# A change to a kernel

A Trainium2 kernel in raw Bass for eight cores. Each change is traced through the code before it is run; then its result is given, and at the end why.

## The inputs

From the reference program:

~~~python
kernel_name = 'mk_prb_d1_jaxref_4096_8c814d'
def setup_inputs(seed: int = 0):
    np.random.seed(seed)
    _w = jnp.asarray
    def _L0_attn_setup():
        import jax, jax.numpy as jnp
        import numpy as np
        BH = 32
        BW = 32
        key = jax.random.key(seed)
        k1, k2, k3, k4 = jax.random.split(key, 4)
        B, S, K, N = (2, 2048, 4096, 4096)
        data = jax.random.normal(k1, (B, S, K), dtype=jnp.float32)
        weight = jax.random.normal(k2, (N, K), dtype=jnp.float32) * 0.02
        bias = jax.random.normal(k3, (N,), dtype=jnp.float32) * 0.02
        Nb, Kb = (N // BH, K // BW)
        block_on = jax.random.uniform(k4, (Nb, Kb)) < 0.3
        mask = jnp.repeat(jnp.repeat(block_on, BH, axis=0), BW, axis=1).astype(jnp.int32)
        return {'data': data, 'mask': mask, 'weight': weight, 'bias': bias}
    _L0_attn_in = _L0_attn_setup()
    def _L0_ffn_setup():
        import jax, jax.numpy as jnp
        import numpy as np
        import math
        E, DK, R = (8, 32, 16)
        SCALING = 16.0 / 16.0
        key = jax.random.key(seed)
        ks = jax.random.split(key, 7)
        Bt, S, Din, Dout = (4, 2048, 4096, 4096)
        x = jax.random.normal(ks[0], (Bt, S, Din), jnp.float32)
        W = jax.random.normal(ks[1], (Dout, Din), jnp.float32) * 0.02
        b = jnp.zeros((Dout,), jnp.float32)
        Wq = jax.random.normal(ks[2], (E * DK, Din), jnp.float32) * 0.02
        Wk = jax.random.normal(ks[3], (E * DK, Din), jnp.float32) * 0.02
        A = jax.random.normal(ks[4], (E, R, Din), jnp.float32) * 0.02
        Bm = jax.random.normal(ks[5], (E, Dout, R), jnp.float32) * 0.02
        return {'x': x, 'W': W, 'b': b, 'Wq': Wq, 'Wk': Wk, 'A': A, 'Bm': Bm}
    _L0_ffn_in = _L0_ffn_setup()
    _d = {
        "L0_attn_data": _L0_attn_in["data"],
        "L0_attn_mask": _L0_attn_in["mask"],
        "L0_attn_weight": _L0_attn_in["weight"],
        "L0_attn_bias": _L0_attn_in["bias"],
        "L0_ffn_W": _L0_ffn_in["W"],
        "L0_ffn_b": _L0_ffn_in["b"],
        "L0_ffn_Wq": _L0_ffn_in["Wq"],
        "L0_ffn_Wk": _L0_ffn_in["Wk"],
        "L0_ffn_A": _L0_ffn_in["A"],
        "L0_ffn_Bm": _L0_ffn_in["Bm"],
    }
    _x0 = _d["L0_attn_data"]
    _d["L0_attn_data"] = jax.random.normal(jax.random.fold_in(jax.random.key(seed), 1), (8, 2048, 4096), dtype=_x0.dtype)
    del _x0
    return _d
~~~

## The kernel

This version passes the check below.

~~~python
import numpy as np
import ml_dtypes
from contextlib import ExitStack
import concourse.bass as bass
import concourse.mybir as mybir
from concourse.bass_utils import run_bass_kernel_spmd
F32 = mybir.dt.float32
BF16 = mybir.dt.bfloat16
I32 = mybir.dt.int32
AF = mybir.ActivationFunctionType
ALU = mybir.AluOpType
AX = mybir.AxisListType
NCORE = 8
T = 2048
D = 4096
NT = 16
NSUB = 64
NCH = 8
NJ = 16
NSTG = 5
NLENT = 16
RING = 20
EPS = 1e-5
ISQ32 = float(1.0 / np.sqrt(32.0))
NTILE = NCH * NT
FIRST = 7
ENTER = (0, 1, 2, 4)
HEAD = len(ENTER)
STATS = (4,) + (2,) * 15
POOLED = (2,) * 4 + (3,) * 12
MASKS = (0, 0, 0, 0, 0, 0, 2, 2, 2, 2, 2, 2, 2, 2, 0, 0)
H_OUT = {9: 0, 13: 1}
def scored_at(r):
    return {4: (0,), 5: (1, 2), 6: (3, 4)}.get(r, (r - 2,) if r >= 7 else ())
def stats_done(r):
    return sum(STATS[:r + 1])
def act_stats(r):
    return sum(8 - 2 * n for n in STATS[:r])
def applied(s):
    ti, k = divmod(s, 4)
    n = POOLED[ti]
    if k < n:
        return "g_app", sum(POOLED[:ti]) + k + 1
    return "a_app", 4 * ti - sum(POOLED[:ti]) + k - n + 1
def lent_tile(slot):
    return NT - 1 - (slot - NSTG) // 2
def staging_plan():
    slot_of, use_of, wait_for = {}, {}, {}
    last = [(-1 - i, None) for i in range(NSTG + NLENT)][::-1]
    uses = [0] * (NSTG + NLENT)
    count = 0
    def put(piece, sem, value, tile=NT):
        nonlocal count
        open_to = [b for b in range(NSTG + NLENT) if b < NSTG or tile < lent_tile(b)
                   or (piece[0] == "x" and tile == lent_tile(b))]
        b = min(open_to, key=lambda i: last[i][0])
        uses[b] += 1
        slot_of[piece], use_of[piece], wait_for[piece] = b, uses[b], last[b][1]
        last[b] = (count, (sem, value))
        count += 1
    m = 0
    for ti in range(NT):
        for s in range(4 * ti, 4 * ti + 4):
            put(("x", s), *applied(s), ti)
        for _ in range(MASKS[ti]):
            put(("m", 0, m), "v_mask", m + 1, ti)
            m += 1
    for c in range(NCH):
        if c:
            for j in range(NJ):
                put(("m", c, j), "v_mask", 16 * c + j + 1)
        for j in range(NJ):
            put(("w", c, j), "v_mix", 16 * c + j + 1)
            put(("W", c, j), "v_mix", 16 * c + j + 1)
    return slot_of, use_of, wait_for
SLOT, USE, FREED = staging_plan()
def in_own_tile(r):
    return [s for s in range(4 * r, 4 * r + 4)
            if SLOT["x", s] >= NSTG and lent_tile(SLOT["x", s]) == r]
def pieces_at(sigma):
    return {7: range(0, 4), 8: range(4, 7), 9: range(7, 10), 10: range(10, 13),
            11: range(13, 16)}.get(sigma, ())
def blocks_step(c):
    return 14 if c == 0 else 13
def groups_at(step):
    c, sigma = divmod(step, 16)
    out = []
    if sigma <= 5 and 1 <= c < NCH:
        out.append((c, sigma + 2))
    if 0 <= sigma - blocks_step(c) <= 1 and c + 1 < NCH:
        out.append((c + 1, sigma - blocks_step(c)))
    return out
def build_nc():
    nc = bass.Bass("TRN2", target_bir_lowering=False)
    xs_d = nc.dram_tensor("xs", [NSUB, 128, 1024], F32, kind="ExternalInput").ap()
    xr_d = nc.dram_tensor("xr", [NCH, NT, 128, 512], F32, kind="ExternalInput").ap()
    mask_d = nc.dram_tensor("mask", [NCH, NJ, 128, 1024], I32, kind="ExternalInput").ap()
    wa_d = nc.dram_tensor("wa", [NCH, NJ, 128, 1024], F32, kind="ExternalInput").ap()
    wf_d = nc.dram_tensor("wf", [NCH, NJ, 128, 1024], F32, kind="ExternalInput").ap()
    wqk_d = nc.dram_tensor("wqk", [8, 128, 2048], F32, kind="ExternalInput").ap()
    wh_d = nc.dram_tensor("wh", [2, 128, 2048], F32, kind="ExternalInput").ap()
    BmT_d = nc.dram_tensor("BmT", [NCH, 128, 512], F32, kind="ExternalInput").ap()
    biasA_d = nc.dram_tensor("biasA", [NCH, 512], F32, kind="ExternalInput").ap()
    biasB_d = nc.dram_tensor("biasB", [NCH, 512], F32, kind="ExternalInput").ap()
    bd_d = nc.dram_tensor("bd", [128, 128], BF16, kind="ExternalInput").ap()
    idb_d = nc.dram_tensor("idb", [128, 128], BF16, kind="ExternalInput").ap()
    qm_d = nc.dram_tensor("qm", [128, 128], F32, kind="ExternalInput").ap()
    out_d = nc.dram_tensor("out", [NCH, NT, 128, 512], F32, kind="ExternalOutput").ap()
    XN = nc.alloc_sbuf_tensor("XN", [128, NJ * T], F32)
    WH = nc.alloc_sbuf_tensor("WH", [128, T], BF16)
    WR = nc.alloc_sbuf_tensor("WR", [128, RING * 1024], BF16)
    STG = nc.alloc_sbuf_tensor("STG", [128, NSTG * 1024], F32)
    R2 = nc.alloc_sbuf_tensor("R2", [128, 3072], F32)
    bd_sb = nc.alloc_sbuf_tensor("bd_sb", [128, 128], BF16)
    idb_sb = nc.alloc_sbuf_tensor("idb_sb", [128, 128], BF16)
    qm_sb = nc.alloc_sbuf_tensor("qm_sb", [128, 128], F32)
    BME = nc.alloc_sbuf_tensor("BME", [128, 512], BF16)
    MS = nc.alloc_sbuf_tensor("MS", [128, 256], BF16)
    SMALL = nc.alloc_sbuf_tensor("SMALL", [128, 148], F32)
    PS = nc.alloc_psum_tensor("PS", [128, 4096], F32)
    xn_words = XN.ap().rearrange("p (t j k) -> p t j k", t=NT, j=NJ)
    xn = XN.ap().bitcast(BF16).rearrange("p (t j k two) -> p t j two k", t=NT, j=NJ, two=2)
    wc = WR.ap().rearrange("p (u two n) -> p u two n", two=2, n=512)
    wh = WR.ap()[:, 16 * 1024:20 * 1024].rearrange("p (q n) -> p q n", n=128)
    def stage(piece):
        b = SLOT[piece]
        if b < NSTG:
            return STG.ap()[:, b * 1024:(b + 1) * 1024]
        at = lent_tile(b) * 2048 + (b - NSTG) % 2 * 1024
        return XN.ap()[:, at:at + 1024]
    def xb(s):
        b = s % 4
        return R2.ap()[:, b * 512:(b + 1) * 512]
    def q_sb(ti):
        return R2.ap()[:, 2048 + (ti % 2) * 256:2048 + (ti % 2) * 256 + 256]
    prod = R2.ap()[:, 2560:2816]
    sc = R2.ap()[:, 2816:2944]
    ex = R2.ap()[:, 2944:3072]
    wexp = R2.ap()[:, 0:1024].bitcast(BF16)
    def xres(j):
        return R2.ap()[:, (j % 3) * 512:(j % 3) * 512 + 512]
    def bias_c(c):
        return R2.ap()[:, 1536 + (c % 2) * 512:1536 + (c % 2) * 512 + 512]
    def bmt_c(c):
        return R2.ap()[:, 2560 + (c % 2) * 256:2560 + (c % 2) * 256 + 256].bitcast(BF16)
    def small(at, n):
        return SMALL.ap()[:, at:at + n]
    def bnst(k):
        return small(12 * k if k < 2 else 120 + 12 * (k - 2), 12)
    def stt(r):
        return small(24 + 8 * (r % 2), 8)
    def m2p(n):
        return small(144, n)
    m2s = small(42, 4)
    var_t = small(46, 4)
    sd_t = small(114, 4)
    def rstd_t(r):
        return small(50 + 8 * (r % 2), 4)
    def nmr_t(r):
        return small(54 + 8 * (r % 2), 4)
    mx_t = small(66, 16)
    z_t = small(82, 16)
    zr_t = small(98, 16)
    def bank(b):
        return PS.ap()[:, b * 512:(b + 1) * 512]
    def st_ps(r):
        return bank(6 + r % 2)[:, 0:8]
    def pairs2(ap):
        return ap.rearrange("p (s two) -> p two s", two=2)
    junk = WH.ap()[:, 1024:2048]
    def bme(c):
        return BME.ap()[:, (c % 2) * 256:(c % 2) * 256 + 256]
    es = ExitStack()
    S = {}
    for name in (
        ["c_qm", "c_ld"] + ["st%d" % i for i in range(NSTG + NLENT)]
        + ["qw%d" % i for i in range(8)] + ["hw%d" % i for i in range(2)]
        + ["xr%d" % i for i in range(3)] + ["ot%d" % i for i in range(3)]
        + ["bi0", "bi1", "bt0", "bt1"]
        + ["v_bs", "v_bn", "v_x", "v_var", "v_rc", "v_rs", "v_pr", "v_post", "v_mask", "v_bme",
           "v_mul", "v_mix", "v_sm", "v_sub", "v_wx", "v_wh", "v_ev"]
        + ["a_st", "a_m2", "a_sq", "a_app", "a_q", "a_h", "a_exp"]
        + ["p_m", "p_gen", "p_last", "p_h", "p_bd", "p_tr", "p_free", "p_acc"]
        + ["g_m2", "g_e2", "g_app", "g_xb"]
    ):
        S[name] = es.enter_context(nc.semaphore(name))
    first_sem = min(h.num for h in S.values())
    assert max(h.num for h in S.values()) == first_sem + len(S) - 1
    with nc.Block() as blk:
        @blk.sync
        def _(sync):
            sync.sem_clear(range(first_sem, first_sem + len(S)))
    with nc.Block() as blk:
        @blk.sync
        def _(sync):
            def load(piece, src):
                if FREED[piece]:
                    sync.wait_ge(S[FREED[piece][0]], FREED[piece][1])
                sync.dma_start(stage(piece), src).then_inc(S["st%d" % SLOT[piece]], 16)
            m = 0
            for ti in range(NT):
                for s in range(4 * ti, 4 * ti + 4):
                    load(("x", s), xs_d[s])
                if ti == 3:
                    sync.dma_start(bd_sb.ap(), bd_d).then_inc(S["c_ld"], 16)
                    sync.dma_start(idb_sb.ap(), idb_d).then_inc(S["c_ld"], 16)
                for _ in range(MASKS[ti]):
                    load(("m", 0, m), mask_d[0, m].bitcast(F32))
                    m += 1
            for c in range(NCH):
                if c:
                    for j in range(NJ):
                        load(("m", c, j), mask_d[c, j].bitcast(F32))
                for j in range(NJ):
                    load(("w", c, j), wa_d[c, j])
                    load(("W", c, j), wf_d[c, j])
        @blk.gpsimd
        def _(g):
            def qk_load(i):
                g.dma_start(WR.ap()[:, i * 2048:(i + 1) * 2048], wqk_d[i])\
                    .then_inc(S["qw%d" % i], 16)
            def wh_load(i):
                g.dma_start(WR.ap()[:, (8 + i) * 2048:(9 + i) * 2048], wh_d[i])\
                    .then_inc(S["hw%d" % i], 16)
            def squares(r):
                g.wait_ge(S["v_bn"], stats_done(r))
                n = STATS[r]
                mean, var = pairs2(stt(r))[:, 0, 0:n], pairs2(stt(r))[:, 1, 0:n]
                g.tensor_tensor(m2p(n), mean, mean, op=ALU.mult).then_inc(S["g_m2"], 1)
                g.wait_ge(S["g_m2"], r + 1)
                g.tensor_tensor(var, var, m2p(n), op=ALU.add).then_inc(S["g_e2"], 1)
            def normalise(r):
                for k in range(POOLED[r]):
                    s = 4 * r + k
                    if k == 0:
                        g.wait_ge(S["v_rs"], r + 1)
                    if s >= 4:
                        g.wait_ge(S["v_x"], s - 3)
                    g.tensor_scalar(xb(s).bitcast(BF16), stage(("x", s)), rstd_t(r)[:, k:k + 1],
                                    nmr_t(r)[:, k:k + 1], op0=ALU.mult, op1=ALU.add)\
                        .then_inc(S["g_app"], 1)
            def bias_load(c):
                src_a = bass.AP(biasA_d.tensor, biasA_d.offset + c * 512, [[0, 128], [1, 512]])
                src_b = bass.AP(biasB_d.tensor, biasB_d.offset + c * 512, [[0, 128], [1, 512]])
                g.dma_start(bias_c(c), src_a).then_inc(S["bi%d" % (c % 2)], 16)
                g.wait_ge(S["bi%d" % (c % 2)], 32 * (c // 2) + 16)
                g.dma_start(bias_c(c), src_b, accum_op=ALU.add).then_inc(S["bi%d" % (c % 2)], 16)
            def bmt_load(c):
                g.dma_start(bmt_c(c), BmT_d[c]).then_inc(S["bt%d" % (c % 2)], 16)
            for r in range(NT):
                squares(r)
                if r < HEAD:
                    qk_load(2 * r)
                    qk_load(2 * r + 1)
                normalise(r)
                if r == HEAD:
                    wh_load(0)
                    wh_load(1)
            g.wait_ge(S["v_x"], NSUB)
            bias_load(0)
            g.wait_ge(S["v_post"], NT)
            bmt_load(0)
            g.wait_ge(S["v_wx"], 1)
            bias_load(1)
            bmt_load(1)
            for j in range(NTILE):
                c = j // NT
                if j % NT == 4 and c >= 1 and c + 1 < NCH:
                    g.wait_ge(S["g_xb"], NT * c)
                    bias_load(c + 1)
                    g.wait_ge(S["p_acc"], NT * c)
                    bmt_load(c + 1)
                g.wait_ge(S["bi%d" % (c % 2)], 32 * (c // 2) + 32)
                g.wait_ge(S["xr%d" % (j % 3)], 16 * (j // 3 + 1))
                g.tensor_tensor(xres(j), xres(j), bias_c(c), op=ALU.add)\
                    .then_inc(S["g_xb"], 1)
        @blk.scalar
        def _(a):
            a.dma_start(qm_sb.ap(), qm_d).then_inc(S["c_qm"], 16)
            def own_stats(r, pieces):
                if r >= 2:
                    a.wait_ge(S["p_m"], r - 1)
                for k in pieces:
                    s = 4 * r + k
                    n = act_stats(r) + 2 * (k - STATS[r])
                    a.wait_ge(S["st%d" % SLOT["x", s]], 16 * USE["x", s])
                    if n:
                        a.wait_ge(S["a_st"], n)
                    a.activation(junk, stage(("x", s)), AF.Identity, bias=0.0,
                                 scale=1.0 / 1024.0, accum_out=stt(r)[:, 2 * k:2 * k + 1])\
                        .then_inc(S["a_st"], 1)
                    a.wait_ge(S["a_st"], n + 1)
                    a.activation(junk, stage(("x", s)), AF.Square, bias=0.0,
                                 scale=1.0 / 32.0, accum_out=stt(r)[:, 2 * k + 1:2 * k + 2])\
                        .then_inc(S["a_st"], 1)
            def normalise(r):
                a.wait_ge(S["v_rs"], r + 1)
                for k in range(POOLED[r], 4):
                    s = 4 * r + k
                    if s >= 4:
                        a.wait_ge(S["v_x"], s - 3)
                    a.activation(xb(s).bitcast(BF16), stage(("x", s)), AF.Identity,
                                 bias=nmr_t(r)[:, k:k + 1], scale=rstd_t(r)[:, k:k + 1])\
                        .then_inc(S["a_app"], 1)
            def scores_q(ti):
                if ti < NT - 1:
                    a.wait_ge(S["p_gen"], ti + 1)
                else:
                    a.wait_ge(S["p_last"], 4)
                if ti >= 2:
                    a.wait_ge(S["v_post"], ti - 1)
                a.activation(q_sb(ti), bank(ti % 5)[:, 0:256], AF.Identity, bias=0.0,
                             scale=ISQ32).then_inc(S["a_q"], 1)
            def h_out(gi):
                a.wait_ge(S["p_h"], gi + 1)
                a.activation(WH.ap()[:, gi * 512:(gi + 1) * 512], bank(5), AF.Identity, bias=0.0,
                             scale=1.0).then_inc(S["a_h"], 1)
            a.wait_ge(S["c_qm"], 16)
            a.activation(sd_t, qm_sb.ap()[:, 0:4], AF.Sqrt, bias=0.0, scale=1.0)\
                .then_inc(S["a_sq"], 1)
            for r in range(NT):
                if r not in (1, 5):
                    own_stats(r, range(STATS[r], 4))
                if r == 0:
                    own_stats(1, (2,))
                a.wait_ge(S["p_m"], r + 1)
                a.activation(m2s, pairs2(st_ps(r))[:, 0, :], AF.Square).then_inc(S["a_m2"], 1)
                a.wait_ge(S["v_var"], r + 1)
                a.activation(sd_t, var_t, AF.Sqrt, bias=0.0, scale=1.0).then_inc(S["a_sq"], 1)
                if r == 0:
                    own_stats(1, (3,))
                if r == 4:
                    own_stats(5, (2, 3))
                normalise(r)
                for ti in scored_at(r):
                    scores_q(ti)
                if r in H_OUT:
                    h_out(H_OUT[r])
            h_out(2)
            for ti in range(14, NT):
                scores_q(ti)
            h_out(3)
            a.wait_ge(S["v_sub"], 1)
            a.activation(ex, sc, AF.Exp, bias=0.0, scale=1.0).then_inc(S["a_exp"], 1)
            def res_load(j):
                a.dma_start(xres(j), xr_d[j // NT, j % NT]).then_inc(S["xr%d" % (j % 3)], 16)
            a.wait_ge(S["p_tr"], 2)
            for j in range(3):
                res_load(j)
            for j in range(NTILE):
                a.wait_ge(S["v_ev"], j + 1)
                a.dma_start(out_d[j // NT, j % NT], xres(j)).then_inc(S["ot%d" % (j % 3)], 16)
                if 1 <= j and j + 2 < NTILE:
                    a.wait_ge(S["ot%d" % ((j - 1) % 3)], 16 * ((j - 1) // 3 + 1))
                    res_load(j + 2)
            for b in range(3):
                a.wait_ge(S["ot%d" % b], 16 * len(range(b, NTILE, 3)))
        @blk.vector
        def _(v):
            def moments(r):
                before = stats_done(r) - STATS[r]
                pieces = range(STATS[r])
                for k in pieces:
                    s = 4 * r + k
                    v.wait_ge(S["st%d" % SLOT["x", s]], 16 * USE["x", s])
                    if r >= 1:
                        v.wait_ge(S["v_bn"], before - max(0, STATS[r - 1] - k - 1))
                    x = stage(("x", s))
                    v.bn_stats(bnst(k)[:, 0:6], x[:, 0:512]).then_inc(S["v_bs"], 1)
                    v.bn_stats(bnst(k)[:, 6:12], x[:, 512:1024]).then_inc(S["v_bs"], 1)
                if r >= 2:
                    v.wait_ge(S["p_m"], r - 1)
                for k in pieces:
                    v.wait_ge(S["v_bs"], 2 * before + 2 * k + 2)
                    v.bn_aggr(stt(r)[:, 2 * k:2 * k + 2], bnst(k)).then_inc(S["v_bn"], 1)
            def factors(r):
                v.wait_ge(S["a_m2"], r + 1)
                v.scalar_tensor_tensor(var_t, pairs2(st_ps(r))[:, 1, :], EPS, m2s,
                                       op0=ALU.add, op1=ALU.subtract).then_inc(S["v_var"], 1)
                v.wait_ge(S["a_sq"], r + 2)
                v.reciprocal(rstd_t(r), sd_t).then_inc(S["v_rc"], 1)
                v.wait_ge(S["v_rc"], r + 1)
                v.scalar_tensor_tensor(nmr_t(r), pairs2(st_ps(r))[:, 0, :], -1.0, rstd_t(r),
                                       op0=ALU.mult, op1=ALU.mult).then_inc(S["v_rs"], 1)
            def turn(r):
                for s in in_own_tile(r):
                    v.wait_ge(S[applied(s)[0]], applied(s)[1])
                for k in range(4):
                    s = 4 * r + k
                    v.wait_ge(S[applied(s)[0]], applied(s)[1])
                    v.transpose(xn_words[:, r, :, k * 32:(k + 1) * 32],
                                xb(s).rearrange("p (j i) -> p j i", i=32))\
                        .then_inc(S["v_x"], 1)
            def scores(ti):
                v.wait_ge(S["a_q"], ti + 1)
                if ti >= 1:
                    v.wait_ge(S["v_post"], ti)
                v.tensor_tensor(prod, bank(ti % 5)[:, 256:512], q_sb(ti), op=ALU.mult)\
                    .then_inc(S["v_pr"], 1)
                v.wait_ge(S["v_pr"], ti + 1)
                v.tensor_reduce(sc[:, 8 * ti:8 * ti + 8],
                                prod.rearrange("p (e d) -> p e d", d=32),
                                axis=AX.X, op=ALU.add).then_inc(S["v_post"], 1)
            def mask_sum(c, j):
                v.wait_ge(S["st%d" % SLOT["m", c, j]], 16 * USE["m", c, j])
                if c >= 1:
                    v.wait_ge(S["p_bd"], c)
                with nc.allow_low_precision(reason="sums of 64 zeros and ones are exact in bf16"):
                    v.tensor_reduce(MS.ap()[:, j * 16:(j + 1) * 16],
                                    stage(("m", c, j)).bitcast(I32)
                                    .rearrange("p (b r) -> p b r", r=64),
                                    axis=AX.X, op=ALU.add).then_inc(S["v_mask"], 1)
            def blocks_on(c):
                v.wait_ge(S["p_bd"], c + 1)
                if c >= 2:
                    v.wait_ge(S["v_mul"], 16 * (c - 1))
                v.tensor_scalar(bme(c), bank(7)[:, 256:512], 0.0, None, op0=ALU.is_gt)\
                    .then_inc(S["v_bme"], 1)
            def mix(c, j):
                u = 16 * c + j
                v.wait_ge(S["st%d" % SLOT["w", c, j]], 16 * USE["w", c, j])
                w4 = stage(("w", c, j)).rearrange("p (two b r) -> p two b r", two=2, r=32)
                blk_on = bme(c)[:, 16 * j:16 * j + 16]
                v.wait_ge(S["v_bme"], c + 1)
                v.tensor_tensor(
                    w4, w4,
                    bass.AP(blk_on.tensor, blk_on.offset,
                            [list(blk_on.ap[0]), [0, 2], [1, 16], [0, 32]]),
                    op=ALU.mult).then_inc(S["v_mul"], 1)
                v.wait_ge(S["st%d" % SLOT["W", c, j]], 16 * USE["W", c, j])
                if u < NJ:
                    v.wait_ge(S["p_last"], u // 4 + 1)
                elif u < RING:
                    v.wait_ge(S["p_h"], 4)
                else:
                    v.wait_ge(S["p_free"], (u - RING) // 2 + 1)
                v.wait_ge(S["v_mul"], u + 1)
                v.tensor_tensor(WR.ap()[:, (u % RING) * 1024:(u % RING + 1) * 1024],
                                stage(("w", c, j)), stage(("W", c, j)), op=ALU.add)\
                    .then_inc(S["v_mix"], 1)
            def evac(j):
                v.wait_ge(S["p_acc"], j + 1)
                v.wait_ge(S["g_xb"], j + 1)
                v.tensor_tensor(xres(j), bank(j % 7), xres(j), op=ALU.add)\
                    .then_inc(S["v_ev"], 1)
            m = 0
            for r in range(NT):
                moments(r)
                if r > HEAD:
                    turn(r - 1)
                for ti in scored_at(r - 1):
                    scores(ti)
                if r >= 1:
                    for _ in range(MASKS[r - 1]):
                        mask_sum(0, m)
                        m += 1
                factors(r)
                if r < HEAD:
                    turn(r)
            for j in range(m, NJ):
                mask_sum(0, j)
            blocks_on(0)
            turn(NT - 1)
            scores(13)
            mix(0, 0)
            mix(0, 1)
            mix(0, 2)
            scores(14)
            mix(0, 3)
            scores(15)
            sc3 = sc.rearrange("p (t e) -> p t e", e=8)
            ex3 = ex.rearrange("p (t e) -> p t e", e=8)
            v.wait_ge(S["v_post"], NT)
            v.tensor_reduce(mx_t, sc3, axis=AX.X, op=ALU.max).then_inc(S["v_sm"], 1)
            v.wait_ge(S["v_sm"], 1)
            v.tensor_tensor(sc3, sc3, mx_t.broadcast_to((128, 16, 8)), op=ALU.subtract)\
                .then_inc(S["v_sub"], 1)
            mix(0, 4)
            v.wait_ge(S["a_exp"], 1)
            v.tensor_reduce(z_t, ex3, axis=AX.X, op=ALU.add).then_inc(S["v_sm"], 1)
            v.wait_ge(S["v_sm"], 2)
            v.reciprocal(zr_t, z_t).then_inc(S["v_sm"], 1)
            v.wait_ge(S["v_sm"], 3)
            ex_b = bass.AP(ex.tensor, ex.offset, [list(ex.ap[0]), [8, 16], [1, 8], [0, 16]])
            zr_b = bass.AP(zr_t.tensor, zr_t.offset,
                           [list(zr_t.ap[0]), [1, 16], [0, 8], [0, 16]])
            v.tensor_tensor(wexp.rearrange("p (t e r) -> p t e r", t=16, e=8), ex_b, zr_b,
                            op=ALU.mult).then_inc(S["v_wx"], 1)
            for j in range(5, NJ):
                mix(0, j)
                if j in (11, 13):
                    half = 0 if j == 11 else 1
                    v.wait_ge(S["p_tr"], half + 1)
                    v.wait_ge(S["a_h"], 4)
                    hs = WH.ap()[:, half * 1024:(half + 1) * 1024]
                    v.tensor_tensor(hs, hs, bank(7).bitcast(BF16), op=ALU.mult)\
                        .then_inc(S["v_wh"], 1)
            for j in range(FIRST):
                evac(j)
                mask_sum(1, 2 * j)
                mask_sum(1, 2 * j + 1)
            mask_sum(1, 14)
            mask_sum(1, 15)
            for step in range(FIRST, NTILE + 7):
                if step - 7 >= FIRST:
                    evac(step - 7)
                c, sigma = divmod(step, 16)
                if c + 1 < NCH:
                    if c >= 1:
                        for j in pieces_at(sigma):
                            mask_sum(c + 1, j)
                    if sigma == blocks_step(c):
                        blocks_on(c + 1)
                for cc, gi in groups_at(step):
                    mix(cc, 2 * gi)
                    mix(cc, 2 * gi + 1)
        @blk.tensor
        def _(t):
            def join_stats(r):
                if STATS[r] < 4:
                    t.wait_ge(S["a_st"], act_stats(r + 1))
                if r >= 2:
                    t.wait_ge(S["v_rs"], r - 1)
                t.wait_ge(S["g_e2"], r + 1)
                t.matmul(st_ps(r), qm_sb.ap(), stt(r), start=True, stop=True)\
                    .then_inc(S["p_m"], 1)
            def gen(ti, first, last):
                if first == 0:
                    t.wait_ge(S["v_x"], 4 * ti + 4)
                    if ti >= 5:
                        t.wait_ge(S["v_post"], ti - 4)
                for i in range(first, last):
                    if ti == 0:
                        t.wait_ge(S["qw%d" % i], 16)
                    for j in (2 * i, 2 * i + 1):
                        for two in range(2):
                            mm = t.matmul(bank(ti % 5), xn[:, ti, j, two, :], wc[:, j, two, :],
                                          start=(j == 0 and two == 0),
                                          stop=(j == 15 and two == 1))
                    if ti == NT - 1 and i % 2 == 1:
                        mm.then_inc(S["p_last"], 1)
                    elif ti < NT - 1 and i == 7:
                        mm.then_inc(S["p_gen"], 1)
            def gen_h(q):
                gi, part = divmod(q, 4)
                if q == 0:
                    t.wait_ge(S["hw0"], 16)
                    t.wait_ge(S["hw1"], 16)
                if part == 0:
                    t.wait_ge(S["v_x"], 16 * gi + 16)
                    if gi >= 1:
                        t.wait_ge(S["a_h"], gi)
                for i in range(8 * part, 8 * part + 8):
                    mm = t.matmul(bank(5).rearrange("p (t k) -> p t k", t=4), wh[:, i, :],
                                  xn[:, 4 * gi:4 * gi + 4, i // 2, i % 2, :],
                                  start=(i == 0), stop=(i == 31))
                if part == 3:
                    mm.then_inc(S["p_h"], 1)
            def blocks(c):
                t.wait_ge(S["v_mask"], 16 * (c + 1))
                if c >= 1:
                    t.wait_ge(S["v_bme"], c)
                    t.wait_ge(S["v_wh"], 2)
                t.matmul(bank(7)[:, 256:512], bd_sb.ap(), MS.ap(), start=True, stop=True)\
                    .then_inc(S["p_bd"], 1)
            def turn_w(half):
                t.wait_ge(S["v_wx"], 1)
                if half == 0:
                    t.wait_ge(S["v_bme"], 1)
                else:
                    t.wait_ge(S["v_wh"], 1)
                for i in range(8):
                    ti = half * 8 + i
                    mm = t.transpose(bank(7).bitcast(BF16)[:, i * 128:(i + 1) * 128],
                                     wexp[:, ti * 128:(ti + 1) * 128], idb_sb.ap())
                mm.then_inc(S["p_tr"], 1)
            def main(j, u, two):
                ti = j % NT
                return t.matmul(bank(j % 7), xn[:, ti, u % NJ, two, :],
                                wc[:, u % RING, two, :],
                                start=(u % NJ == 0 and two == 0), stop=False)
            def low_rank(j):
                c, ti = divmod(j, NT)
                if ti == 0:
                    t.wait_ge(S["bt%d" % (c % 2)], 16 * (c // 2 + 1))
                if j == 0:
                    t.wait_ge(S["v_wh"], 2)
                t.matmul(bank(j % 7), WH.ap()[:, ti * 128:(ti + 1) * 128], bmt_c(c),
                         start=False, stop=True).then_inc(S["p_acc"], 1)
            t.wait_ge(S["c_qm"], 16)
            for i in range(8):
                for ti in range(HEAD):
                    if i == ENTER[ti]:
                        join_stats(ti)
                if i == 5:
                    join_stats(HEAD)
                for ti in range(HEAD):
                    if i == 7 and ti == 2:
                        join_stats(HEAD + 1)
                    if i >= ENTER[ti]:
                        gen(ti, 0 if i == ENTER[ti] else i, i + 1)
            for ti in range(HEAD, NT):
                if HEAD < ti < NT - 1:
                    join_stats(ti + 1)
                if ti == 13:
                    t.wait_ge(S["c_ld"], 32)
                    blocks(0)
                gen(ti, 0, 8)
                gen_h(ti - HEAD)
            for q in range(NT - HEAD, NT):
                gen_h(q)
            t.wait_ge(S["v_post"], NT)
            t.wait_ge(S["v_rs"], NT)
            for u in range(12):
                t.wait_ge(S["v_mix"], u + 1)
                for two in range(2):
                    for j in range(FIRST):
                        if u == 0 and two == 0 and j == 5:
                            t.wait_ge(S["a_h"], 4)
                        main(j, u, two)
                if u == 7:
                    turn_w(0)
                if u == 10:
                    turn_w(1)
            for j in range(FIRST):
                for u in range(12, NJ):
                    if j == 0:
                        t.wait_ge(S["v_mix"], u + 1)
                    for two in range(2):
                        main(j, u, two)
                low_rank(j)
            for step in range(FIRST, NTILE + 7):
                if step // 16 + 1 < NCH and step % 16 == blocks_step(step // 16):
                    blocks(step // 16 + 1)
                for gi in range(7, -1, -1):
                    j = step - gi
                    if not FIRST <= j < NTILE:
                        continue
                    c = j // NT
                    if gi == 0:
                        t.wait_ge(S["v_ev"], j - 6)
                    if j % NT == 0:
                        t.wait_ge(S["v_mix"], 16 * c + 2 * gi + 2)
                    for u in (16 * c + 2 * gi, 16 * c + 2 * gi + 1):
                        for two in range(2):
                            mm = main(j, u, two)
                    if j % NT == NT - 1:
                        mm.then_inc(S["p_free"], 1)
                    if gi == 7:
                        low_rank(j)
    es.close()
    return nc
def kernel(L0_attn_data, L0_attn_mask, L0_attn_weight, L0_attn_bias,
           L0_ffn_W, L0_ffn_b, L0_ffn_Wq, L0_ffn_Wk, L0_ffn_A, L0_ffn_Bm):
    x_full = np.asarray(L0_attn_data, np.float32).reshape(NCORE, T, D)
    mask = np.asarray(L0_attn_mask, np.int32)
    w = np.asarray(L0_attn_weight, np.float32)
    W = np.asarray(L0_ffn_W, np.float32)
    def weights(m):
        return np.ascontiguousarray(
            m.reshape(8, 512, 4, 16, 32, 2).transpose(0, 3, 2, 4, 5, 1)).reshape(8, 16, 128, 1024)
    mask_l = np.ascontiguousarray(
        mask.reshape(8, 16, 32, 4, 16, 32, 2).transpose(0, 4, 3, 5, 1, 6, 2)
    ).reshape(8, 16, 128, 1024)
    qk = np.concatenate([np.asarray(L0_ffn_Wq, np.float32),
                         np.asarray(L0_ffn_Wk, np.float32)], axis=0)
    wqk_l = np.ascontiguousarray(
        qk.reshape(512, 4, 8, 2, 32, 2).transpose(2, 1, 4, 3, 5, 0)).reshape(8, 128, 2048)
    wh_l = np.ascontiguousarray(
        np.asarray(L0_ffn_A, np.float32).reshape(128, 4, 2, 8, 32, 2)
        .transpose(2, 1, 4, 3, 5, 0)).reshape(2, 128, 2048)
    BmT = np.asarray(L0_ffn_Bm, np.float32).transpose(0, 2, 1).reshape(128, 8, 512)
    BmT_l = np.ascontiguousarray(BmT.transpose(1, 0, 2))
    biasA = np.asarray(L0_attn_bias, np.float32).reshape(8, 512)
    biasB = np.asarray(L0_ffn_b, np.float32).reshape(8, 512)
    p = np.arange(128)
    bd = (p[:, None] // 16 == p[None, :] // 16).astype(ml_dtypes.bfloat16)
    idb = np.eye(128).astype(ml_dtypes.bfloat16)
    qm = np.where(p[:, None] % 32 == p[None, :] % 32, 0.25, 0.0).astype(np.float32)
    nc = build_nc()
    shared = dict(mask=mask_l, wa=weights(w), wf=weights(W), wqk=wqk_l, wh=wh_l, BmT=BmT_l,
                  biasA=biasA, biasB=biasB, bd=bd, idb=idb, qm=qm)
    in_maps = []
    for c in range(NCORE):
        xc = x_full[c]
        in_maps.append(dict(
            xs=np.ascontiguousarray(
                xc.reshape(64, 32, 4, 1024).transpose(0, 2, 1, 3)).reshape(64, 128, 1024),
            xr=np.ascontiguousarray(xc.reshape(16, 128, 8, 512).transpose(2, 0, 1, 3)),
            **shared))
    res = run_bass_kernel_spmd(nc, in_maps, core_ids=list(range(NCORE)))
    out = np.stack([np.asarray(res.results[c]["out"]).transpose(1, 2, 0, 3).reshape(T, D)
                    for c in range(NCORE)], axis=0)
    return out.reshape(8, 2048, 4096)
~~~

## The check

Each version is built for the chip and then run in the instruction-level simulator with its race detector on. The run must end, and the outputs must be finite and agree with the reference within bounds. A version can fail by a data race, a semaphore race, a deadlock, NaN or inf, wrong values, a read of memory that it has not written, or a refusal by the build. The simulator fills memory that was never written with NaN and refuses most reads of bytes that still belong to an earlier tile. The race detector takes semaphore waits and drains, with what follows from them, as order. Queue order serves between TensorE's matmuls and transposes, except in the row-tile case below; on another engine it does not order a compute instruction's write after an earlier compute instruction's read, whatever the distance. It also counts as data races, when nothing orders them, two engines on one PSUM bank and 32-partition quadrant, reads included; two matmuls from different row tiles of one tiling mode into one bank and quadrant; and two Pool instructions in which different Q7 cores both read or both write the same 16 partitions, the cores being counted from each operand's start partition. A wait on an engine's compute instruction covers its earlier compute instructions. Most reads of SBUF or PSUM bytes last written under another tensor's name are refused, padding included.

## Change 1, to the kernel above

~~~diff
--- before.py
+++ after.py
@@ -26,6 +26,8 @@
 FIRST = 7
 ENTER = (0, 1, 2, 4)
 HEAD = len(ENTER)
+ASIDE = 2
+REUSE = {("w", 0, 1): ("w", 0, 0), ("W", 0, 1): ("W", 0, 0)}
 STATS = (4,) + (2,) * 15
 POOLED = (2,) * 4 + (3,) * 12
 MASKS = (0, 0, 0, 0, 0, 0, 2, 2, 2, 2, 2, 2, 2, 2, 0, 0)
@@ -53,7 +55,9 @@
         nonlocal count
         open_to = [b for b in range(NSTG + NLENT) if b < NSTG or tile < lent_tile(b)
                    or (piece[0] == "x" and tile == lent_tile(b))]
-        b = min(open_to, key=lambda i: last[i][0])
+        if piece in (("x", 62), ("x", 63)):
+            open_to.remove(3)
+        b = slot_of[REUSE[piece]] if piece in REUSE else min(open_to, key=lambda i: last[i][0])
         uses[b] += 1
         slot_of[piece], use_of[piece], wait_for[piece] = b, uses[b], last[b][1]
         last[b] = (count, (sem, value))
@@ -163,6 +167,8 @@
     zr_t = small(98, 16)
     def bank(b):
         return PS.ap()[:, b * 512:(b + 1) * 512]
+    def aside(j):
+        return WH.ap()[:, 1024:2048] if j == 0 else R2.ap()[:, 0:512].bitcast(BF16)
     def st_ps(r):
         return bank(6 + r % 2)[:, 0:8]
     def pairs2(ap):
@@ -179,7 +185,7 @@
         + ["bi0", "bi1", "bt0", "bt1"]
         + ["v_bs", "v_bn", "v_x", "v_var", "v_rc", "v_rs", "v_pr", "v_post", "v_mask", "v_bme",
            "v_mul", "v_mix", "v_sm", "v_sub", "v_wx", "v_wh", "v_ev"]
-        + ["a_st", "a_m2", "a_sq", "a_app", "a_q", "a_h", "a_exp"]
+        + ["a_st", "a_m2", "a_sq", "a_app", "a_q", "a_by", "a_h", "a_exp"]
         + ["p_m", "p_gen", "p_last", "p_h", "p_bd", "p_tr", "p_free", "p_acc"]
         + ["g_m2", "g_e2", "g_app", "g_xb"]
     ):
@@ -311,6 +317,11 @@
                     a.wait_ge(S["v_post"], ti - 1)
                 a.activation(q_sb(ti), bank(ti % 5)[:, 0:256], AF.Identity, bias=0.0,
                              scale=ISQ32).then_inc(S["a_q"], 1)
+            def put_by(j):
+                a.wait_ge(S["v_mix"], j + 1)
+                a.wait_ge(S["p_last"], 1)
+                a.activation(WR.ap()[:, j * 1024:(j + 1) * 1024], aside(j), AF.Identity, bias=0.0,
+                             scale=1.0).then_inc(S["a_by"], 1)
             def h_out(gi):
                 a.wait_ge(S["p_h"], gi + 1)
                 a.activation(WH.ap()[:, gi * 512:(gi + 1) * 512], bank(5), AF.Identity, bias=0.0,
@@ -336,9 +347,11 @@
                     scores_q(ti)
                 if r in H_OUT:
                     h_out(H_OUT[r])
+            scores_q(14)
+            for j in range(ASIDE):
+                put_by(j)
             h_out(2)
-            for ti in range(14, NT):
-                scores_q(ti)
+            scores_q(15)
             h_out(3)
             a.wait_ge(S["v_sub"], 1)
             a.activation(ex, sc, AF.Exp, bias=0.0, scale=1.0).then_inc(S["a_exp"], 1)
@@ -416,8 +429,7 @@
                     v.wait_ge(S["v_mul"], 16 * (c - 1))
                 v.tensor_scalar(bme(c), bank(7)[:, 256:512], 0.0, None, op0=ALU.is_gt)\
                     .then_inc(S["v_bme"], 1)
-            def mix(c, j):
-                u = 16 * c + j
+            def gate(c, j):
                 v.wait_ge(S["st%d" % SLOT["w", c, j]], 16 * USE["w", c, j])
                 w4 = stage(("w", c, j)).rearrange("p (two b r) -> p two b r", two=2, r=32)
                 blk_on = bme(c)[:, 16 * j:16 * j + 16]
@@ -427,6 +439,18 @@
                     bass.AP(blk_on.tensor, blk_on.offset,
                             [list(blk_on.ap[0]), [0, 2], [1, 16], [0, 32]]),
                     op=ALU.mult).then_inc(S["v_mul"], 1)
+            def put_aside(j):
+                v.wait_ge(S["st%d" % SLOT["W", 0, j]], 16 * USE["W", 0, j])
+                if j == 0:
+                    v.wait_ge(S["a_st"], act_stats(NT))
+                else:
+                    v.wait_ge(S["v_x"], NSUB)
+                v.wait_ge(S["v_mul"], j + 1)
+                v.tensor_tensor(aside(j), stage(("w", 0, j)), stage(("W", 0, j)), op=ALU.add)\
+                    .then_inc(S["v_mix"], 1)
+            def mix(c, j):
+                u = 16 * c + j
+                gate(c, j)
                 v.wait_ge(S["st%d" % SLOT["W", c, j]], 16 * USE["W", c, j])
                 if u < NJ:
                     v.wait_ge(S["p_last"], u // 4 + 1)
@@ -454,19 +478,21 @@
                     for _ in range(MASKS[r - 1]):
                         mask_sum(0, m)
                         m += 1
+                if r == NT - 1:
+                    blocks_on(0)
+                    gate(0, 0)
+                    put_aside(0)
                 factors(r)
                 if r < HEAD:
                     turn(r)
-            for j in range(m, NJ):
-                mask_sum(0, j)
-            blocks_on(0)
             turn(NT - 1)
             scores(13)
-            mix(0, 0)
-            mix(0, 1)
+            gate(0, 1)
+            put_aside(1)
             mix(0, 2)
             scores(14)
             mix(0, 3)
+            mix(0, 4)
             scores(15)
             sc3 = sc.rearrange("p (t e) -> p t e", e=8)
             ex3 = ex.rearrange("p (t e) -> p t e", e=8)
@@ -475,7 +501,8 @@
             v.wait_ge(S["v_sm"], 1)
             v.tensor_tensor(sc3, sc3, mx_t.broadcast_to((128, 16, 8)), op=ALU.subtract)\
                 .then_inc(S["v_sub"], 1)
-            mix(0, 4)
+            for j in range(5, 8):
+                mix(0, j)
             v.wait_ge(S["a_exp"], 1)
             v.tensor_reduce(z_t, ex3, axis=AX.X, op=ALU.add).then_inc(S["v_sm"], 1)
             v.wait_ge(S["v_sm"], 2)
@@ -484,9 +511,10 @@
             ex_b = bass.AP(ex.tensor, ex.offset, [list(ex.ap[0]), [8, 16], [1, 8], [0, 16]])
             zr_b = bass.AP(zr_t.tensor, zr_t.offset,
                            [list(zr_t.ap[0]), [1, 16], [0, 8], [0, 16]])
+            v.wait_ge(S["a_by"], ASIDE)
             v.tensor_tensor(wexp.rearrange("p (t e r) -> p t e r", t=16, e=8), ex_b, zr_b,
                             op=ALU.mult).then_inc(S["v_wx"], 1)
-            for j in range(5, NJ):
+            for j in range(8, NJ):
                 mix(0, j)
                 if j in (11, 13):
                     half = 0 if j == 11 else 1
@@ -611,6 +639,7 @@
                 gen_h(q)
             t.wait_ge(S["v_post"], NT)
             t.wait_ge(S["v_rs"], NT)
+            t.wait_ge(S["a_by"], ASIDE)
             for u in range(12):
                 t.wait_ge(S["v_mix"], u + 1)
                 for two in range(2):
@@ -618,9 +647,9 @@
                         if u == 0 and two == 0 and j == 5:
                             t.wait_ge(S["a_h"], 4)
                         main(j, u, two)
-                if u == 7:
+                if u == 5:
                     turn_w(0)
-                if u == 10:
+                if u == 8:
                     turn_w(1)
             for j in range(FIRST):
                 for u in range(12, NJ):
~~~

### Trace

1. The hunks, in order.
 - `ASIDE`, `REUSE`: constants for pieces ("w",0,1) and ("W",0,1).
 - `put`: x62 and x63 may not take slot 3; the REUSE pieces inherit a slot.
 - `aside(j)`: WH columns 1024:2048 for j=0, R2 words 0:512 as bf16 for j=1.
 - New semaphore `a_by`.
 - `put_by` on ScalarE copies `aside(j)` into WR block j.
 - ScalarE tail: `scores_q(14)`, two `put_by`, `h_out(2)`, `scores_q(15)`, `h_out(3)`.
 - `mix` is split into `gate` and the rest; `put_aside` is new.
 - VectorE: `blocks_on(0)`, `gate(0, 0)`, `put_aside(0)` move into r=15 before `factors(15)`; the leftover mask loop goes; mixes 4 to 7 are reordered; `wexp` waits on `a_by`.
 - TensorE waits `a_by`; `turn_w` moves to u=5 and u=8.

2. Removed mask loop. MASKS sums to 8·2=16, the last pair under index 13, consumed at r=14. So m=16 before r=15 and the removed loop was empty. Closed by `for _ in range(MASKS[r - 1])`.

3. Does the staging plan make `gate(0, 0)` wait on tile 15 (a deadlock before `factors(15)`)? Initial order is slot 0 oldest. Puts 0 to 35 go round 21 slots. Tile 8: x in 15–18, masks in 0,1. Tile 9: x 2–5, masks 6,7. Tile 10: x 8–11, masks 12,13. Tile 11: x 14,0,1,2, masks 3,4. Tile 12: x 5–8, masks 9,10. Tile 13: x52–55 in 0,1,2,3, masks 4,5. Tile 14: x56–59 in 6,7,8,0. Tile 15: x60 in 1, x61 in 2, x62 (slot 3 barred) in 4, x63 in 5. Then with tile=NT only slots 0–4 are open: w(0,0) takes 3, last x55, and W(0,0) takes 0, last x59. Both wait on applications of tiles 13 and 14, which need v_rs ≤ 15, given before r=15's factors. No cycle. The REUSE pieces wait `v_mix` 1, which `put_aside(0)` gives.

4. Does `put_aside(0)` stall? `act_stats(16)` = 15·4 = 60, given by `own_stats(15)`, which precedes ScalarE's wait for p_m 16. It needs p_m 14 only. It also covers ScalarE's junk writes into WH 1024:2048. No stall and no overlap there.

5. `blocks_on(0)` reads `bank(7)[:, 256:512]`. What else touches bank 7 near r=15? `st_ps(15)` is `bank(6 + 15 % 2)[:, 0:8]`, bank 7. TensorE at ti=13 does `blocks(0)` and p_bd; at ti=14 it does `join_stats(15)`, a matmul into bank 7 on all 128 partitions.
 Formerly `blocks_on(0)` stood after `factors(15)`, whose `v.wait_ge(S["a_m2"], r + 1)` follows p_m=16; so `join_stats(15)` had finished. Now `blocks_on(0)` precedes it and waits only `p_bd` ≥ 1.
 Does anything order the matmul after the read? `join_stats(15)` waits a_st 60, v_rs 14 and g_e2 16. g_e2 16 needs v_bn = stats_done(15), given by `moments(15)`, which is before `blocks_on(0)`. v_rs 14 is from r=13. a_st 60 waits for x62, x63 loads and p_m 14; x62's slot is freed by a mask of v_mask, x63's likewise. TensorE's own path (gen(13): v_x 56, v_post 9) needs nothing later. None carries `v_bme`.
 Does anything order the read after the matmul? VectorE before `blocks_on(0)` waits for tile 14's application (v_rs 15, p_m 15) and `scores(12)` (a_q 13, p_gen 13). All precede `join_stats(15)`. So the two are unordered: a TensorE write and a VectorE read in one bank and all quadrants. The Trainium skill's PSUM page says such a pair collides even at disjoint columns. This is a finding.

6. `put_by(0)` reads WH 1024:2048 on ScalarE; the following `h_out(2)` writes WH 1024:1536 on the same engine. Is there a wait between? `put_by(1)` waits v_mix 2 and p_last 1; `h_out(2)` waits p_h 3, raised by TensorE after gen_h(11). TensorE's `a_by` wait comes only after all gen_h. No wait on `a_by` stands between that read and that write, and on ScalarE queue order does not place a write after an earlier read under the check. A second data race.

7. `put_aside(1)` writes R2 0:512, which is `xb(0)`. It waits v_x 64, so the transposes, and through them both normalisers' writes, are done. `put_by(1)` reads after v_mix 2. `wexp` overwrites R2 0:1024 after `a_by` 2. Closed by `v.wait_ge(S["a_by"], ASIDE)`.

8. `put_by` writes WR blocks 0 and 1, read by gen as `wc[:, 0..1]`. `p_last` 1 follows gen(15) i=1, so j=0..3 of the last tile are past. TensorE's main reads follow `a_by` 2. Operands are SBUF bf16 on ScalarE, legal.

9. Deadlock in the tail? `put_by(1)` needs v_mix 2, after `scores(13)` (a_q 14, issued in ScalarE's r=15 iteration). mix(0,4) needs p_last 2, before h_out matters: gen(15) finishes before any wait for a_h 3, which is at q=12. `scores(15)` needs `scores_q(15)`, after h_out(2) (p_h 3 from gen_h(11)), fine. mixes 5–7 need p_last 2 only.

10. `turn_w(0)` at u=5 waits v_wx, which follows mix(0,7); mixes up to 15 need only p_last, not TensorE's main products. `turn_w(1)` at u=8 waits v_wh 1, after mix(0,11) and a_h 4, reachable since gen_h is over. No cycle.

11. Weighing. The build has legal operands and the semaphore chains end. The bank 7 pair in step 5 is met first, at r=15, and is unordered by any semaphore on every schedule; the WH rewrite in step 6 follows. A missing order of this kind should be reported as a data race before values matter, so the forecast is a data race.

Verdict before the run: it fails with a data race (chance of passing: 4 in 100).

### Result

The version failed with a data race.

~~~text
PsumBankConflict: PSUM bank conflict (core 0): DVE READ(PS) and the earlier PE WRITE(PS) both use PSUM bank 7, partitions 0-31, and nothing orders them: the earlier instruction is PE instruction #545 and engine DVE is only synchronized with PE instructions through #504.
Prior Instruction I-5251 :  PE Matmult out=[dt.float32@PS_set+3584:[[4096, 128], [1, 8]]] in=[dt.float32@SMALL_set+32:[[148, 128], [1, 8]], dt.float32@qm_sb_set:[[128, 128], [1, 128]]] start_tensor_calc=True stop_tensor_calc=True tile_size=(128, 128) tile_position=(0, 0)  update:S[p_m]++1
Current Instruction I-2935 : DVE TensorScalarPtr out=[dt.bfloat16@BME_set:[[512, 128], [1, 256]]] in=[dt.float32@PS_set+3840:[[4096, 128], [1, 256]], 0] op0=AluOpType.is_gt reverse0=False op1=AluOpType.bypass reverse1=False apply_transpose=False is_tensor_scalar_addr=False is_scalar_tensor_tensor=False is_tensor_tensor_scan=False negate_second_output=False  update:S[v_bme]++1
~~~

## Trying a fix

Step 5 found this fault: PE #545 (I-5251) is `join_stats(15)`, DVE I-2935 is `blocks_on(0)`, both in bank 7; VectorE knows PE only through #504. TensorE must wait for `v_bme` 1 there, keeping the early read. The unordered WH rewrite of step 6 needs an `a_by` wait before `h_out(2)`.

~~~diff
--- before.py
+++ after.py
@@ -351,4 +351,5 @@
             for j in range(ASIDE):
                 put_by(j)
+            a.wait_ge(S["a_by"], ASIDE)
             h_out(2)
             scores_q(15)
@@ -550,4 +551,6 @@
                 if r >= 2:
                     t.wait_ge(S["v_rs"], r - 1)
+                if r == NT - 1:
+                    t.wait_ge(S["v_bme"], 1)
                 t.wait_ge(S["g_e2"], r + 1)
                 t.matmul(st_ps(r), qm_sb.ap(), stt(r), start=True, stop=True)\
~~~

The statistics matmul now follows the bank 7 read. The new risk is a cycle, but `blocks_on(0)` needs only `p_bd` 1, tile 14's application and `scores(12)`, all fed by TensorE work before `join_stats(15)`. The `a_by` wait ends once both copies finish; `put_aside(1)` needs `a_q` 14, issued earlier. A further race among the moved WH, R2 and WR accesses is the remaining risk, and recounting them finds none. Chance of passing: 88 in 100.

The patched version passed the check.

The run confirms the two waits together; neither was tested alone, and the patched version was not run on a chip. The patch cures the fault, and TensorE now stands until VectorE's early read is done. "TensorE must wait" is too strong: `blocks_on(0)` before `moments(15)` would order the pair through `g_e2`. "needs only" is false: the read also stands behind `moments(15)`, with its `st` loads and `p_m` 14.

## Why change 1 failed

The PSUM bank rule decides: the check list states it, and so does the Trainium skill's PSUM page. In the passing kernel the wait for `a_m2` 16 in `factors(15)` protected the read.

A run on a chip could be harmed: the skill page reports error 1004 and wrong read data when such accesses overlap, even at disjoint columns. This kernel's overlap was not tried on a chip.

The trace in hindsight. Step 5 decided it.

Step 4 "It needs p_m 14 only": `own_stats(15)` also waits on its `st` loads and `a_st`, and follows `normalise(14)` on ScalarE, which waits `v_rs` 15, hence `p_m` 15.
Step 9 "mixes 5–7 need p_last 2 only": they also wait on `st` loads, `v_bme` and `v_mul`.
Step 10 "mixes up to 15 need only p_last, not TensorE's main products": the same waits apply. Mixes 12 and 13 also stand on VectorE behind the wait for `p_tr` 1, and mixes 14 and 15 behind `p_tr` 2. TensorE raises these after its main products of u up to 5 and up to 8. There is still no cycle: of the mixes, those products wait only for `v_mix` up to 9, and mixes 2 to 8 stand before both waits.
None of these changes the finding.

The second fault, in step 6, is supported by the code but by no message. The patched version does not have it, because ScalarE waits for `a_by` 2 before `h_out(2)`.

To carry over. When an engine's read or write of a PSUM bank is moved past a wait, list every other engine's access to that bank and 32-partition quadrant, other columns included, and find a chain of waits or drains ordering each.
